# A change to a kernel

A Trainium2 kernel in raw Bass. Each change is traced through the code before it is run; then its result is given, and at the end why.

## The inputs

From the reference program:

~~~python
kernel_name = 'mk_recurrent_d2_jaxref_r8_e56ce1'
~~~

The reference program's inputs, by name, type and shape:

~~~text
L0_attn_x: float32 [4, 512, 128]
L0_attn_Wq: float32 [128, 128]
L0_attn_Wk: float32 [128, 128]
L0_attn_Wv: float32 [128, 128]
L0_attn_Wo: float32 [128, 128]
L0_attn_bo: float32 [128]
L0_attn_lambda_q1: float32 [8]
L0_attn_lambda_k1: float32 [8]
L0_attn_lambda_q2: float32 [8]
L0_attn_lambda_k2: float32 [8]
L0_attn_delta_gain: float32 [8]
L0_attn_cos_head_delta: float32 [8]
L0_attn_cos_logit_scale_raw: float32 []
L0_attn_subln_weight: float32 [16]
L0_ffn_Wqkv: float32 [384, 128]
L0_ffn_bqkv: float32 [384]
L0_ffn_Wo: float32 [128, 128]
L0_ffn_bo: float32 [128]
L0_ffn_g1: float32 [128]
L0_ffn_be1: float32 [128]
L0_ffn_g2: float32 [128]
L0_ffn_be2: float32 [128]
L0_ffn_Wg: float32 [8, 128]
L0_ffn_W1: float32 [8, 128, 512]
L0_ffn_b1: float32 [8, 512]
L0_ffn_W2: float32 [8, 512, 128]
L0_ffn_b2: float32 [8, 128]
L1_attn_in_proj_w: float32 [4, 512, 128]
L1_attn_conv_w: float32 [4, 256, 4]
L1_attn_conv_b: float32 [4, 256]
L1_attn_x_proj_w: float32 [4, 40, 256]
L1_attn_dt_proj_w: float32 [4, 256, 8]
L1_attn_dt_proj_b: float32 [4, 256]
L1_attn_A_log: float32 [4, 256, 16]
L1_attn_D: float32 [4, 256]
L1_attn_out_proj_w: float32 [4, 128, 256]
L1_ffn_router_w: float32 [8, 128]
L1_ffn_rg: float32 [8, 128, 512]
L1_ffn_ru: float32 [8, 128, 512]
L1_ffn_rd: float32 [8, 512, 128]
L1_ffn_sg: float32 [128, 1024]
L1_ffn_su: float32 [128, 1024]
L1_ffn_sd: float32 [1024, 128]
~~~

## The kernel

This version passes the check below. Parts that the changes do not touch are left out, as marked.

~~~python
import concourse.bass as bass
from concourse import mybir
from contextlib import ExitStack
fp32 = mybir.dt.float32
bf16 = mybir.dt.bfloat16
u32 = mybir.dt.uint32
ALU = mybir.AluOpType
ACT = mybir.ActivationFunctionType
AX = mybir.AxisListType
P = 128
B, N, D = 4, 512, 128
T = B * N
# ... lines 13 to 32 left out
def build_stages(nc, A, out):
    keep = ExitStack()
    with keep:
        def sb(stack, name, shape, dtype=fp32):
            return stack.enter_context(nc.sbuf_tensor(name, shape, dtype))
# ... lines 38 to 53 left out
        with keep0:
# ... lines 55 to 402 left out
            with st2:
# ... lines 404 to 438 left out
                sem = lambda name: st2.enter_context(nc.semaphore(name))
# ... lines 440 to 444 left out
                s_cst, s_ones, s_cum, s_rk, s_rows, s_zf, s_scat, s_dch = map(sem, ("consts2", "ones_ready2", "counts_ready", "ranks2", "rows_known2", "rows_cleared2", "scattered2", "vector_steps2"))
# ... lines 446 to 454 left out
                with nc.Block() as block:
# ... lines 456 to 469 left out
                    def _(sp):
# ... lines 471 to 485 left out
                        def turn(q, more):
# ... lines 487 to 506 left out
                    def _(pool):
# ... lines 508 to 535 left out
                        def turn(q, more):
                            for k in range(PER):
                                if k == 2 and more:
                                    pool.wait_ge(s_pvd, unit(q, 4))
                                    copy_v(q * 2 + 2, 0)
                                pool.wait_ge(s_dn, blk(q, k + 1))
                                gather_weights(q, q * PER + (k + AHEAD), k % 2, k + AHEAD)
                            if more:
                                pool.wait_ge(s_pvd, unit(q, 8))
                                copy_v(q * 2 + 3, 1)
# ... lines 546 to 551 left out
                    def _(pe):
# ... lines 553 to 608 left out
                        def turn(q, u):
                            pe.wait_ge(s_pvs, unit(q, u + 1))
                            for t in range(4):
                                last = nc.tensor.transpose(bank_pv[:, P * t:P * t + P], pvs[:, P * t:P * t + P], ident[:, :])
                            last.then_inc(s_pvt, 1)
# ... lines 614 to 746 left out
            with st3:
# ... lines 748 to 763 left out
                sem = lambda name: st3.enter_context(nc.semaphore(name))
# ... lines 765 to 886 left out
        with st4:
# ... lines 888 to 924 left out
            sem = lambda name: st4.enter_context(nc.semaphore(name))
# ... lines 926 to 935 left out
            with nc.Block() as block:
                @block.sync
                def _(sp):
# ... lines 939 to 961 left out
                    def turn(q, more):
                        for i in range(2):
                            if more:
                                sp.wait_ge(s_tc, at(q, 2, i + 1))
                                sp.wait_ge(s_clr, 1)
                                load_rows(q * 2 + (2 + i), i)
                            sp.wait_ge(s_ec, at(q, 2, i + 1))
                            sp.wait_ge(s_clr, 1)
                            for k in range(3):
                                n = min(P, CAP - P * k)
                                sp.dma_start(eo_dram[bass.ds((q * 2 + i) * CAP + P * k, n), :], eo[0:n, i, k, :]).then_inc(s_es[i], 16)
                            if more:
                                load_weights(q * 2 + (2 + i), i)
# ... lines 975 to 1000 left out
                def _(pe):
                    for s in (s_gu, s_od, s_tp, s_gu8, s_ed):
                        pe.sem_inc(s, LEAD)
                    mm = nc.tensor.matmul
# ... lines 1005 to 1061 left out
                def _(act):
# ... lines 1063 to 1067 left out
                    nc.scalar.activation(pr[:, :, :], pr[:, :, :], ACT.Exp).then_inc(s_e4, 1)
                    act.preload_act_table(ACT.Silu)
                    with act.Fori(0, 4) as c:
# ... lines 1071 to 1075 left out
                        nc.scalar.activation(GATE[:, bass.ds(c * 4, 4), :], o_bank[:, :, :], ACT.Copy).then_inc(s_oc, 1)
                    def keep_rows(q, i):
                        act.wait_ge(s_tp, at(q, 2, i + 1))
                        act.wait_ge(s_ed, at(q, 2, i - 1))
                        nc.scalar.activation(xgT[:, i, :], x_bank[:, 0:CAP], ACT.Copy).then_inc(s_tc, 1)
                    def experts(q, more):
                        for i in range(2):
# ... lines 1083 to 1094 left out
                            nc.scalar.activation(eo[0:CAP - 2 * P, i, 2, :], e_bank[0:CAP - 2 * P, 2, :], ACT.Copy).then_inc(s_ec, 1)
# ... lines 1096 to 1169 left out
        with st5:
            UN = 32
            DR, HR, MR, KR = 8, 8, 8, 4
            DIRECT = 3
            y_bank = [st5.enter_context(nc.psum_tensor(f"y_bank{i}", [P, 512], fp32)) for i in range(2)]
            dbx = [st5.enter_context(nc.psum_tensor(f"dbx{i}", [P, 512], fp32)) for i in range(3)]
            slots = st5.enter_context(nc.psum_tensor("slots", [P, 3, 512], fp32))
            slot = [slots[:, i, :] for i in range(3)]
            dt_dram = nc.dram_tensor("dt_turn", [2, 256, 512], fp32).ap()
# ... lines 1179 to 1189 left out
            dtr = sb(st5, "dtr", [P, 2, 8, 512])
            scaled = sb(st5, "scaled", [P, 2, 4, 8, 4, 32])
            Cc = sb(st5, "Cc", [P, 5, 512])
            Bb = sb(st5, "Bb", [P, 2, 512])
            BT = sb(st5, "BT", [P, 2, 4, 16])
            xc = sb(st5, "xc", [P, 2, 2, 512])
            du = sb(st5, "du", [P, 2, 2, 512])
            spread = sb(st5, "spread_sb", [P, 4, P])
            zs = sb(st5, "zs", [P, 2, 2, 512])
            dt = sb(st5, "dt", [P, 2, 512])
            duT = sb(st5, "duT", [P, 2, 4, 256])
            dbc = sb(st5, "dbc", [41, 512])
            dec = sb(st5, "decay", [P, DR, 512])
            hs = sb(st5, "hs", [P, HR, 512])
            hcm = sb(st5, "hcm", [P, MR, 512])
# ... lines 1205 to 1220 stand in the diff
            for p in range(UN):
                units.append((DIRECT, p // 4) if p % 4 == 3 else main[len(units) - p // 4])
            place = {x: p for p, x in enumerate(units)}
            order_in_main = {x: m for m, x in enumerate(main)}
            at = lambda l, n, per, k: l * (4 * per) + (per * n + k)
            by_parity = lambda l, n, per: l * (2 * per) + per * (n // 2 + 1)
            def wait(engine, semaphore, value):
                if not (isinstance(value, int) and value <= 0):
                    engine.wait_ge(semaphore, value)
            bank_of = [p % 3 for p in range(6)] + [0, 1] + [p % 3 for p in range(24)]
            freed_by = lambda p: max([q for q in range(p) if bank_of[q] == bank_of[p]] + [q - UN for q in range(UN) if bank_of[q] == bank_of[p]])
            first = lambda l, b: isinstance(l, int) and l == 0 and b == 0
# ... lines 1233 to 1241 left out
            with nc.Block() as block:
                @block.sync
                def _(sp):
                    def turn(semaphore, value):
                        if not (isinstance(value, int) and value <= 0):
                            sp.wait_ge(semaphore, value)
                            sp.sem_inc(s_turn, 1)
# ... lines 1249 to 1251 left out
                    def load_z_part(l):
                        sp.dma_start(w_in[:, 256:512], A["w_in"][bass.ds(l, 1), :, 256:512].rearrange("o p e -> p (o e)")).then_inc(s_wz, 16)
                    def load_pre(l):
                        one = lambda x: x[bass.ds(l, 1)]
                        sp.dma_start(w_xp[:, :, :], one(A["w_xp"]).rearrange("o p k e -> p (o k) e")).then_inc(s_wpre, 16)
                        sp.dma_start(w_dt[0:8, :], one(A["w_dt"]).rearrange("o p e -> p (o e)")).then_inc(s_wpre, 16)
                        sp.dma_start(w_dt[40:41, :].rearrange("o (h p) -> o h p", p=P), one(A["pre_cols"])[:, :, 2:4].rearrange("o p h -> o h p"), allow_slow_non_contiguous=True).then_inc(s_wpre, 16)
                        sp.dma_start(pre_cols[:, :], one(A["pre_cols"]).rearrange("o p e -> p (o e)")).then_inc(s_wpre, 16)
                    def load_post(l):
                        sp.dma_start(w_out[:, :, :], A["w_out"][bass.ds(l, 1)].rearrange("o p k e -> p (o k) e")).then_inc(s_wpost, 16)
                    def store_bc(l, n):
                        turn(s_dbc, at(l, n, 1, 1))
                        sp.dma_start(bc_dram[n % 2], dbc[8:40, :]).then_inc(s_bst, 16)
                        turn(s_bst, at(l, n, 16, 16))
# ... lines 1266 to 1268 left out
                    def spread_direct(l, n):
                        turn(s_hc, at(l, n - 1, UN, 0))
                        spread_rows(Bb[:, n % 2, :], n, 4 * DIRECT, s_c3[n % 2])
                        spread_rows(Cc[:, 3 + n % 2, :], n, 16 + 4 * DIRECT, s_c3[n % 2])
                    def spread_c(l, n, k):
                        turn(s_hc, at(l, n - 1, UN, weighed(k, 7)))
                        spread_rows(Cc[:, k, :], n, 16 + 4 * k, s_cb[k])
# ... lines 1276 to 1293 stand in the diff
                        if b == 0:
                            turn(s_wc, l * 4 + 4)
                            load_x_part(l + 1)
                        if b == 3:
                            turn(s_z, at(l, 3, 2, 2))
# ... lines 1299 to 1303 left out
                        if b == 2:
                            turn(s_dtp, at(l, 3, 2, 2))
                            load_pre(l + 1)
                        if b == 0 and not first(l, b):
                            turn(s_op, at(l, 0, 1, 0))
                            load_post(l)
                        spread_c(l, b + 1, 1)
                    sp.wait_ge(s_zero, 1)
                    load_pre(0)
                    sp.dma_start(a_all[:, :, :], A["a_log"]).then_inc(s_cst, 16)
                    sp.dma_start(d_all[:, :, :], A["d_col"].rearrange("l p h -> p l h")).then_inc(s_cst, 16)
                    sp.dma_start(fold[:, :], A["fold"]).then_inc(s_cst, 16)
                    sp.dma_start(spread[:, :, :], A["spread"]).then_inc(s_cst, 16)
# ... lines 1317 to 1324 stand in the diff
                        step(0, b)
                    with sp.Fori(1, 4) as l:
                        for b in range(4):
                            step(l, b)
                    sp.wait_ge(s_cb[0], 64 * 17)
# ... lines 1330 to 1337 stand in the diff
                def _(pool):
                    nc.gpsimd.memset(w_dt[:, :], 0.0).then_inc(s_zero, 1)
# ... lines 1340 to 1343 left out
                    def scale_by_b(l, n, x):
                        j, kk = x % 4, x // 4
                        if x == 0:
                            wait(pool, s_bx, at(l, n - 1, UN, last_of(2) + 1))
                            pool.wait_ge(s_bt, at(l, n, 1, 1))
                            pool.wait_ge(s_dut, at(l, n, 1, 1))
                            pool.sem_inc(s_turn, 1)
                        nc.gpsimd.tensor_scalar(scaled[:, (n + 1) % 2, kk, :, j, :], duT[:, n % 2, kk, :].rearrange("p (g c) -> p g c", c=32),
                                                BT[:, n % 2, kk, 4 + j:5 + j], 1.0, ALU.mult, ALU.mult).then_inc(s_k[1], 1)
                    def weigh(l, b, p):
                        k, g = units[p]
                        pool.wait_ge(s_sc, at(l, b, UN, p + 1))
                        if k == DIRECT:
                            wait(pool, s_fk, at(l, b, 2, g // 4))
                            if g == 0:
                                pool.wait_ge(s_c3[b % 2], by_parity(l, b, 128))
                            nc.gpsimd.tensor_tensor(hck[:, g % KR, :], hs[:, p % HR, :], Cc[:, 3 + b % 2, :], ALU.mult).then_inc(s_hc, 1)
                        else:
                            m, q = order_in_main[k, g], place[k, g - 1]
                            if m % 4 == 1:
                                wait(pool, s_fm, at(l, b, 6, m // 4 - 1))
# ... lines 1365 to 1368 left out
                    def make_tap(l, tap):
# ... lines 1370 to 1372 left out
                        nc.gpsimd.tensor_tensor(w_tap[:, tap, :], w_in[:, 0:256], conv_row[:, tap, :], ALU.mult).then_inc(s_wc, 1)
                    def step(l, b):
                        for p in range(UN):
                            if units[p][0] == DIRECT or units[p][1] % 2 == 1:
                                weigh(l, b, p)
                            if p < 4:
                                for x in range(4 * p, 4 * p + 4) if first(l, b) else (8 + 2 * p, 9 + 2 * p):
                                    scale_by_b(l, b, x)
                            if first(l, b) and p in (4, 6, 8, 10):
                                gather(12 + (p - 4) // 2)
                            if p >= 28:
                                for x in (2 * (p - 28), 2 * (p - 28) + 1):
                                    scale_by_b(l, b + 1, x)
# ... lines 1386 to 1395 stand in the diff
                        for b in range(4):
                            step(l, b)
                @block.tensor
                def _(pe):
                    mm = nc.tensor.matmul
                    def xi(l, n, h, taps, dst=slot):
                        if taps[0] == 0:
                            if h == 1:
                                pe.wait_ge(s_wc, layer(l, n) * 4 + 4)
                                if n >= 4:
                                    pe.wait_ge(s_out, at(l, n - 4, 1, 1))
                                else:
                                    wait(pe, s_out, at(l, n, 1, 1) - 4)
                                if dst is slot:
                                    wait(pe, s_dut, at(l, n, 1, 0))
                        for d in taps:
                            last = mm(dst[h][:, d:512], w_tap[:, 3 - d, P * h:P * h + P], XT[:, n % 4, 0:512 - d], start=(d == 0), stop=(d == 3))
                        if taps[-1] == 3:
                            last.then_inc(s_xi, 1)
                    def z(l, n, h):
                        wait(pe, s_wz, layer(l, n) * 16)
                        pe.wait_ge(s_dut, at(l, n, 1, 1))
                        if h == 1:
                            wait(pe, s_out, at(l, n, 1, -1))
                        elif not first(l, n):
                            pe.wait_ge(s_xc, at(l, n + 1, 2, 2))
                        e = 256 + P * h
                        mm(slot[2 * h][:, :], w_in[:, e:e + P], XT[:, n % 4, :], start=True, stop=True).then_inc(s_z, 1)
                    def x_proj(l, n, h):
                        if h == 0:
                            if not first(l, n):
                                pe.wait_ge(s_zs, at(l, n - 1, 1, 1))
                            pe.wait_ge(s_xc, at(l, n, 2, 2))
                            pe.wait_ge(s_wpre, layer(l, n) * 64 + 64)
                        last = mm(slot[2][0:40, :], w_xp[:, h, :], xc[:, n % 2, h, :], start=(h == 0), stop=(h == 1))
                        if h == 1:
                            last.then_inc(s_xp, 1)
                    def turn_b(l, n):
                        pe.wait_ge(s_dbc, at(l, n, 1, 1))
                        for kk in range(4):
                            last = mm(slot[2][:, 40 * kk:40 * kk + 40], dbc[0:40, P * kk:P * kk + P], ident[0:40, 0:40], start=True, stop=True)
# ... lines 1437 to 1443 stand in the diff
                            pe.wait_ge(s_bt, at(l, n, 1, 1))
                            wait(pe, s_out, at(l, n - 1, 1, 0))
                        else:
                            pe.wait_ge(s_dtc, at(l, n, 1, 2))
                        pe.wait_ge(s_dun, at(l, n, 2, h + 1))
                        for kk in range(4):
                            last = nc.tensor.transpose(slot[2 * h][:, P * kk:P * kk + P], du[:, n % 2, h, P * kk:P * kk + P], ident[:, :])
                        last.then_inc(s_dup, 1)
                    def out_proj(l, b, h):
                        if h == 0:
                            if not (isinstance(l, int) and (l, b) == (3, 3)):
                                pe.wait_ge(s_bt, at(l, b, 1, 3))
                            wait(pe, s_out, at(l, b, 1, 0))
                            pe.wait_ge(s_yv, at(l, b, 2, 2))
                            pe.wait_ge(s_wpost, l * 16 + (0 if b < 0 else 16))
                        last = mm(slot[2][:, :], w_out[:, h, :], zs[:, b % 2, h, :], start=(h == 0), stop=(h == 1))
                        if h == 1:
                            last.then_inc(s_op, 1)
                    def input_of(l, b, p):
                        k, g = units[p]
                        if g == 0:
                            if k == DIRECT:
# ... lines 1466 to 1471 stand in the diff
                        else:
                            for kk in range(4):
                                last = nc.tensor.transpose(dbx[bank_of[p]][:, P * kk:P * kk + P], scaled[:, (b + k) % 2, kk, g, :, :].rearrange("p j c -> p (j c)"), ident[:, :])
                            last.then_inc(s_bx, 1)
                    def start_y(l, b, h):
                        if h == 0:
                            pe.wait_ge(s_dd, l * 2 + 2)
                        wait(pe, s_yv, at(l, b, 2, h - 1))
                        for q in range(4):
                            c = slice(32 * q, 32 * q + 32)
                            last = mm(y_bank[h][c, :], d_diag[:, h, c], xc[:, b % 2, h, :], start=True, stop=False, tile_position=(0, 32 * q), skip_group_check=True)
                        last.then_inc(s_ys, 1)
                    def fold_quad(l, b, k, h):
                        pe.wait_ge(s_hc, at(l, b, UN, weighed(k, 4 * h + 3)))
                        for q in range(4):
                            g = 4 * h + q
                            src = hck[:, g % KR, :] if k == DIRECT else hcm[:, order_in_main[k, g] % MR, :]
                            last = mm(y_bank[h][32 * q:32 * q + 32, :], fold[:, :], src, start=False, stop=((k, h) in ((DIRECT - 1, 0), (DIRECT, 1))), tile_position=(0, 32 * q), skip_group_check=True)
                        last.then_inc(s_fk if k == DIRECT else s_fm, 1)
# ... lines 1491 to 1536 stand in the diff
                    for h in range(2):
                        x_proj(0, 0, h)
                    turn_b(0, 0)
                    for h in range(2):
                        dt_proj(0, 0, h)
# ... lines 1542 to 1556 stand in the diff
                        out_proj(3, 3, h)
                @block.scalar
                def _(act):
                    def silu_xi(l, n, src=slot):
                        act.wait_ge(s_wpre, layer(l, n) * 64 + 64)
                        wait(act, s_ys, at(l, n - 1, 2, 0))
# ... lines 1563 to 1565 left out
                    def silu_z(l, b):
                        wait(act, s_op, at(l, b, 1, -1))
                        act.wait_ge(s_z, at(l, b, 2, 2))
# ... lines 1569 to 1575 stand in the diff
                        wait(act, s_k[1], at(l, n - 1, 16, 0))
                        act.wait_ge(s_dup, at(l, n, 2, 2))
                        nc.scalar.activation(duT[:, n % 2, :, :].rearrange("p k (h c) -> p h k c", c=P), slots[:, 0:3:2, :].rearrange("p h (k c) -> p h k c", c=P), ACT.Copy).then_inc(s_dut, 1)
                    def copy_bt(l, n):
                        wait(act, s_k[1], at(l, n - 1, 16, 0))
# ... lines 1581 to 1587 stand in the diff
                        act.wait_ge(s_dun, at(l, n, 2, 2))
                        nc.scalar.activation(dt[:, :, :], slots[:, 0:2, :], ACT.Copy).then_inc(s_dtc, 1)
                    def copy_first_dt(h):
                        act.wait_ge(s_dun, h + 1)
                        nc.scalar.activation(dt[:, h, :], slot[h][:, :], ACT.Copy).then_inc(s_dtc, 1)
                    def exp_dt(l, n):
                        act.wait_ge(s_ab, at(l, n, 2, 1))
                        nc.scalar.activation(dt[:, :, :], dt[:, :, :], ACT.Exp, scale=-1.0).then_inc(s_ab, 1)
# ... lines 1596 to 1598 left out
                    def copy_out(l, b):
                        act.wait_ge(s_op, at(l, b, 1, 1))
                        nc.scalar.activation(XT[:, b % 4, :], slot[2][:, :], ACT.Copy).then_inc(s_out, 1)
                    def scale_by_b(l, n, k, x):
                        j, kk = x % 4, x // 4
                        if x == 0:
                            if k == 0:
                                wait(act, s_bx, at(l, n - 1, UN, last_of(1) + 1))
                                act.wait_ge(s_bt, at(l, n, 1, 1))
                                act.wait_ge(s_dut, at(l, n, 1, 1))
                            else:
                                act.wait_ge(s_bx, at(l, n, UN, last_of(0) + 1))
                        nc.scalar.activation(scaled[:, (n + k) % 2, kk, :, j, :], duT[:, n % 2, kk, :].rearrange("p (g c) -> p g c", c=32),
                                             ACT.Copy, scale=BT[:, n % 2, kk, 4 * k + j:4 * k + j + 1]).then_inc(s_k[k], 1)
# ... lines 1613 to 1631 stand in the diff
                        n = b + 1
                        if b == 0:
                            a_of_layer(l)
                        for w in range(UN):
                            decay(l, b, w)
                            if w == 0 and not first(l, b):
# ... lines 1638 to 1668 stand in the diff
                    copy_bt(0, 0)
                    abs_dt(0, 0)
                    exp_dt(0, 0)
                    log_dt(0, 0)
                    for h in range(2):
# ... lines 1674 to 1685 stand in the diff
                    act.preload_act_table_set("natural_log_exp_and_others")
                    for b in range(4):
                        step(0, b)
                    with act.Fori(1, 4) as l:
                        for b in range(4):
                            step(l, b)
# ... lines 1692 to 1698 stand in the diff
                    def make_dt(l, n, h):
                        if h == 0:
                            dve.wait_ge(s_ln, at(l, n, 1, 1))
                        nc.vector.scalar_tensor_tensor(slot[h][:, :], slot[h][:, :], 0.0, dt[:, h, :], ALU.max, ALU.add).then_inc(s_dt, 1)
                    def make_du(l, n, h):
                        if h == 0:
                            wait(dve, s_bx, at(l, n - 1, UN, 0))
                        dve.wait_ge(s_dt, at(l, n, 2, h + 1))
                        dve.wait_ge(s_xc, at(l, n, 2, 2))
                        TT(du[:, n % 2, h, :], slot[h][:, :], xc[:, n % 2, h, :], ALU.mult).then_inc(s_dun, 1)
# ... lines 1709 to 1714 left out
                    def mix(b):
                        dve.wait_ge(s_gath[b], 16 * 2 * 4)
                        for i in range(2):
                            for t in range(4):
                                row = GATE[:, 4 * b + t, :]
                                last = nc.vector.scalar_tensor_tensor(row, back[:, b, i, t, :], share[:, i, 4 * b + t:4 * b + t + 1], row, ALU.mult, ALU.add)
                            last.then_inc(s_fin, 1)
                            dve.wait_ge(s_fin, 2 * b + i + 1)
                    def times_b(l, b, g):
                        p = place[DIRECT, g]
                        if g == 0:
                            dve.wait_ge(s_c3[b % 2], by_parity(l, b, 128))
                        dve.wait_ge(s_bx, at(l, b, UN, p + 1))
                        TT(dbx[bank_of[p]][:, :], dbx[bank_of[p]][:, :], Bb[:, b % 2, :], ALU.mult).then_inc(s_mul, 1)
                    def scan(l, b, p):
                        k, g = units[p]
                        dve.wait_ge(s_dec, at(l, b, UN, p + 1))
                        if k == DIRECT:
# ... lines 1733 to 1735 left out
                        wait(dve, s_hc, at(l, b, UN, hc_after[p - HR] if p >= HR else hc_after[p - HR + UN] - UN))
                        nc.vector.tensor_tensor_scan(hs[:, p % HR, :], dec[:, p % DR, :], dbx[bank_of[p]][:, :], 0.0, ALU.mult, ALU.add).then_inc(s_sc, 1)
                    def step(l, b):
                        n = b + 1
                        for u in range(UN):
# ... lines 1741 to 1763 stand in the diff
                        for b in range(4):
                            step(l, b)
                    for h in range(2):
                        gate_y(3, 3, h)
        st6 = ExitStack()
        with st6:
            X = sb(st6, "X6", [P, NT, D])
            bank = [st6.enter_context(nc.psum_tensor(f"s6_bank{i}", [P, 4, D], fp32)) for i in range(4)]
            sem = lambda name: st6.enter_context(nc.semaphore(name))
            s_g6 = sem("gate_ready")
            s_t6, s_r6, s_o6 = map(sem, ("s_by_token", "x_steps", "x_transfers"))
# ... lines 1775 to 1802 left out
def laid_out(i):
# ... lines 1804 to 1810 left out
    spread = np.stack([(np.arange(128)[:, None] == 32 * j + part[None] % 32) for j in range(4)], 1).astype(np.float32)
    a = {
# ... lines 1813 to 1832 left out
        "spread": spread, "fold": np.tile(np.eye(32, dtype=np.float32), (4, 1)),
# ... lines 1834 to 1850 left out
~~~

## The check

Each version is built for the chip and then run in the instruction-level simulator with its race detector on. The run must end, and the outputs must be finite and agree with the reference within bounds. A version can fail by a data race, a semaphore race, a deadlock, NaN or inf, wrong values, a read of memory that it has not written, or a refusal by the build. The simulator fills memory that was never written with NaN and refuses most reads of bytes that still belong to an earlier tile. The race detector takes semaphore waits and drains, with what follows from them, as order. Queue order serves between TensorE's matmuls and transposes, except in the row-tile case below; on another engine it does not order a compute instruction's write after an earlier compute instruction's read, whatever the distance. It also counts as data races, when nothing orders them, two engines on one PSUM bank and 32-partition quadrant, reads included; two matmuls from different row tiles of one tiling mode into one bank and quadrant; and two Pool instructions in which different Q7 cores both read or both write the same 16 partitions, the cores being counted from each operand's start partition. A wait on an engine's compute instruction covers its earlier compute instructions. Most reads of SBUF or PSUM bytes last written under another tensor's name are refused, padding included.

## Change 1, to the kernel above

~~~diff
--- before.py
+++ after.py
@@ -1205,16 +1205,16 @@
             hck = sb(st5, "hck", [P, KR, 512])
             back = dtr[:, 1, :, :].rearrange("p (b i) (t d) -> p b i t d", i=2, d=D)
             sem = lambda name: st5.enter_context(nc.semaphore(name))
-            s_cst, s_wpre, s_wpost, s_wz, s_zero, s_neg = map(sem, ("consts5", "pre_weights", "post_weights", "z_weights", "w_dt_cleared", "a_steps"))
+            s_cst, s_wpre, s_wpost, s_wz, s_zero = map(sem, ("consts5", "pre_weights", "post_weights", "z_weights", "w_dt_cleared"))
             s_xi, s_z, s_xp, s_btp, s_dtp, s_dup, s_op = map(sem, ("xi_in_psum", "z_in_psum", "xproj_in_psum", "bT_in_psum", "dt_in_psum", "duT_in_psum", "out_in_psum"))
             s_xc, s_zs, s_dbc, s_dut, s_bt, s_ab, s_ln, s_out = map(sem, ("xc_ready", "zs_ready", "dbc_ready", "duT_ready", "bT_ready", "abs_and_exp_ready", "softplus_log", "x_of_layer"))
-            s_ac, s_dd = map(sem, ("a_and_d_of_layer", "d_diag_ready"))
+            s_ac, s_dd = map(sem, ("a_negated_and_of_layer", "d_diag_ready"))
             s_dt, s_dtc, s_dun, s_yv = map(sem, ("dt_in_psum_ready", "dt_copied", "du_ready", "yv_ready"))
             s_k = [sem(f"scaled_by_b{k}") for k in range(3)]
             s_bx, s_mul, s_dec, s_sc, s_hc, s_ys, s_fm, s_fk = map(sem, ("dbx_in_psum", "dbx_times_b", "decay_ready", "scan_done", "hc_ready", "y_started", "hcm_folded", "hck_folded"))
             s_bst, s_dst, s_cb, s_c3 = sem("bc_stored"), sem("dt_stored"), [sem(f"c_spread{k}") for k in range(3)], [sem(f"b3_c3_spread{i}") for i in range(2)]
             s_dtr = [sem(f"dt_spread{i}") for i in range(2)]
-            s_gz, s_fin, s_turn, s_one = map(sem, ("rows_cleared5", "mixture_steps", "turns_taken", "ones_row"))
+            s_gz, s_fin, s_turn, s_dsp, s_dcp = map(sem, ("ones_and_rows_cleared", "mixture_steps", "turns_taken", "first_dt_spread", "first_dtr_ready"))
             s_gath = [sem(f"rows_back{b}") for b in range(B)]
             main = [(k, g) for k in range(DIRECT) for g in range(8)]
             units = []
@@ -1276,18 +1276,12 @@
                     def spread_dt(l, n):
                         turn(s_dtc, at(l, n, 1, 2))
                         sp.dma_start(dt_dram[n % 2].rearrange("(h p) t -> p h t", p=P), dt[:, :, :]).then_inc(s_dst, 16)
-                        turn(s_dst, at(l, n, 16, 32))
+                        turn(s_dst, at(l, n, 16, 0))
                         turn(s_dec, at(l, n - 1, UN, 0))
                         if first(l, n - 1):
                             turn(s_fin, 8)
                         for j in range(4):
                             sp.dma_start(dtr[32 * j:32 * j + 32, n % 2, :, :], dt_dram[n % 2].rearrange("(g c) t -> c g t", c=32)).then_inc(s_dtr[n % 2], 16)
-                    def spread_first_dt(h):
-                        turn(s_dtc, h + 1)
-                        sp.dma_start(dt_dram[0, P * h:P * h + P, :], dt[:, h, :]).then_inc(s_dst, 16)
-                        turn(s_dst, 16 * h + 16)
-                        for j in range(4):
-                            sp.dma_start(dtr[32 * j:32 * j + 32, 0, 4 * h:4 * h + 4, :], dt_dram[0, P * h:P * h + P, :].rearrange("(g c) t -> c g t", c=32)).then_inc(s_dtr[h], 16)
                     def step(l, b):
                         if not first(l, b):
                             spread_c(l, b, 2)
@@ -1317,8 +1311,6 @@
                     load_post(0)
                     store_bc(0, 0)
                     spread_direct(0, 0)
-                    for h in range(2):
-                        spread_first_dt(h)
                     for k in range(DIRECT):
                         spread_c(0, 0, k)
                     for b in range(4):
@@ -1330,8 +1322,8 @@
                     sp.wait_ge(s_cb[1], 64 * 17)
                     sp.wait_ge(s_cb[2], 64 * 16)
                     sp.wait_ge(s_c3[0], 128 * 9)
-                    sp.wait_ge(s_dtr[0], 64 * 9)
-                    sp.wait_ge(s_dtr[1], 64 * 9)
+                    sp.wait_ge(s_dtr[0], 64 * 8)
+                    sp.wait_ge(s_dtr[1], 64 * 8)
                     sp.wait_ge(s_wz, 16 * 4)
                     sp.wait_ge(s_wpre, 64 * 5)
                 @block.gpsimd
@@ -1386,10 +1378,16 @@
                             if b == 2 and p in (6, 8, 10, 12):
                                 make_tap(l, (p - 6) // 2)
                     for b in range(3):
-                        pool.wait_ge(s_gz, b + 1)
+                        pool.wait_ge(s_gz, b + 2)
                         for t in range(4 * b, 4 * b + 4):
                             gather(t)
-                    pool.wait_ge(s_gz, 4)
+                        if b == 1:
+                            pool.wait_ge(s_bt, 1)
+                            pool.wait_ge(s_dut, 1)
+                            for x in range(10, 16):
+                                nc.gpsimd.tensor_scalar(scaled[:, 0, x // 4, :, x % 4, :], duT[:, 0, x // 4, :].rearrange("p (g c) -> p g c", c=32),
+                                                        BT[:, 0, x // 4, x % 4:x % 4 + 1], 1.0, ALU.mult, ALU.mult).then_inc(s_k[0], 1)
+                    pool.wait_ge(s_gz, 5)
                     for b in range(4):
                         step(0, b)
                     with pool.Fori(1, 4) as l:
@@ -1437,7 +1435,7 @@
                         last.then_inc(s_btp, 1)
                     def dt_proj(l, n, h):
                         pe.wait_ge(s_dbc, at(l, n, 1, 1))
-                        pe.wait_ge(s_one, 1)
+                        pe.wait_ge(s_gz, 1)
                         mm(slot[h][:, :], w_dt[:, P * h:P * h + P], dbc[:, :], start=True, stop=True).then_inc(s_dtp, 1)
                     def turn_du(l, n, h):
                         if h == 1:
@@ -1466,6 +1464,8 @@
                                 pe.wait_ge(s_dun, at(l, b, 2, 2))
                             else:
                                 pe.wait_ge(s_k[k], at(l, b, 16, 16))
+                        if first(l, b) and p == 0:
+                            pe.wait_ge(s_dcp, 8)
                         wait(pe, s_sc, at(l, b, UN, freed_by(p) + 1))
                         if k == DIRECT:
                             mm(dbx[bank_of[p]][:, :], spread[:, g % 4, :], du[:, b % 2, g // 4, :], start=True, stop=True).then_inc(s_bx, 1)
@@ -1491,46 +1491,44 @@
                     def step(l, b):
                         n = b + 1
                         for v in range(UN):
-                            input_of(l, b, v)
                             if v == 0 and not first(l, b):
                                 z(l, b, 0)
-                            if v in (3, 4):
-                                x_proj(l, n, v - 3)
-                            if v == 6:
+                            input_of(l, b, v)
+                            if v in (1, 2):
+                                x_proj(l, n, v - 1)
+                            if v == 4:
                                 turn_b(l, n)
-                            if v in (7, 8):
-                                dt_proj(l, n, v - 7)
+                            if v in (5, 6):
+                                dt_proj(l, n, v - 5)
                             if not first(l, b):
-                                if v == 5:
+                                if v == 0:
+                                    fold_quad(l, b - 1, 2, 0)
+                                if v == 7:
                                     fold_quad(l, b - 1, 2, 1)
-                                if v == 6:
+                                if v == 8:
                                     fold_quad(l, b - 1, DIRECT, 1)
-                                if v in (13, 14):
-                                    out_proj(l, b - 1, v - 13)
-                            if v in (10, 11):
-                                start_y(l, b, v - 10)
-                            if v == 12:
+                                if v in (14, 15):
+                                    out_proj(l, b - 1, v - 14)
+                            if v in (10, 12):
+                                start_y(l, b, (v - 10) // 2)
+                            if v == 13:
                                 fold_quad(l, b, 0, 0)
-                            if v in (15, 16):
-                                turn_du(l, n, v - 15)
-                            if v == 17:
+                            if v == 16:
                                 fold_quad(l, b, 0, 1)
+                            if v in (17, 18):
+                                turn_du(l, n, v - 17)
+                            if v == 19:
+                                fold_quad(l, b, DIRECT, 0)
                             if v == 20:
-                                fold_quad(l, b, DIRECT, 0)
-                            if v == 21:
                                 fold_quad(l, b, 1, 0)
-                            if v in (18, 19, 22, 23):
-                                tap = (18, 19, 22, 23).index(v)
-                                xi(l, b + 2, 1, (tap,))
-                            if v in (24, 25, 28, 29):
-                                tap = (24, 25, 28, 29).index(v)
-                                xi(l, b + 2, 0, (tap,))
-                            if v == 27:
+                            if v in (21, 22, 23, 24):
+                                xi(l, b + 2, 1, (v - 21,))
+                            if v in (25, 27, 28, 29):
+                                xi(l, b + 2, 0, ((25, 27, 28, 29).index(v),))
+                            if v == 26:
                                 fold_quad(l, b, 1, 1)
                             if v == 30:
                                 z(l, n, 1)
-                            if v == 31:
-                                fold_quad(l, b, 2, 0)
                     every = (0, 1, 2, 3)
                     for h in (1, 0):
                         xi(0, 0, h, every)
@@ -1542,15 +1540,20 @@
                     xi(0, 1, 1, every, y_bank)
                     for h in range(2):
                         turn_du(0, 0, h)
+                    pe.wait_ge(s_cst, 64)
+                    for g in range(8):
+                        pe.wait_ge(s_dtc, g // 4 + 1)
+                        wait(pe, s_dcp, g - 2)
+                        mm(dbx[g % 3][:, :], spread[:, g % 4, :], dt[:, g // 4, :], start=True, stop=True).then_inc(s_dsp, 1)
                     xi(0, 1, 0, every, y_bank)
                     for h in (1, 0):
                         z(0, 0, h)
-                    pe.wait_ge(s_cst, 64)
                     for b in range(4):
                         step(0, b)
                     with pe.Fori(1, 4) as l:
                         for b in range(4):
                             step(l, b)
+                    fold_quad(3, 3, 2, 0)
                     fold_quad(3, 3, 2, 1)
                     fold_quad(3, 3, DIRECT, 1)
                     for h in range(2):
@@ -1569,7 +1572,7 @@
                         nc.scalar.activation(zs[:, b % 2, :, :], slots[:, 0:3:2, :], ACT.Silu).then_inc(s_zs, 1)
                     def copy_dbc(l, n):
                         wait(act, s_bst, at(l, n, 16, 0))
-                        act.wait_ge(s_one, 1)
+                        act.wait_ge(s_gz, 1)
                         act.wait_ge(s_xp, at(l, n, 1, 1))
                         nc.scalar.activation(dbc[0:40, :], slot[2][0:40, :], ACT.Copy).then_inc(s_dbc, 1)
                     def copy_dut(l, n):
@@ -1581,7 +1584,7 @@
                         act.wait_ge(s_btp, at(l, n, 1, 1))
                         nc.scalar.activation(BT[:, n % 2, :, :], slot[2][:, 0:160].rearrange("p (k c) -> p k c", c=40)[:, :, 8:24], ACT.Copy).then_inc(s_bt, 1)
                     def abs_dt(l, n):
-                        wait(act, s_dst, at(l, n, 16, 16) if not first(l, n) else 0)
+                        wait(act, s_dst, at(l, n - 1, 16, 0))
                         act.wait_ge(s_dtp, at(l, n, 2, 2))
                         nc.scalar.activation(dt[:, :, :], slots[:, 0:2, :], ACT.Abs).then_inc(s_ab, 1)
                     def copy_dt(l, n):
@@ -1613,19 +1616,19 @@
                     def d_of_layer(l):
                         wait(act, s_ys, at(l, 0, 2, 0))
                         nc.scalar.activation(d_cur[:, :], d_all[:, bass.ds(l, 1), :].rearrange("p l h -> p (l h)"), ACT.Copy).then_inc(s_ac, 1)
-                        act.wait_ge(s_ac, l * 2 + 2)
+                        act.wait_ge(s_ac, l * 2 + 4)
                         for h in range(2):
                             nc.scalar.activation(d_diag[:, h, :], ident[:, :], ACT.Copy, scale=d_cur[:, h:h + 1]).then_inc(s_dd, 1)
                     def a_of_layer(l):
                         wait(act, s_dec, at(l, 0, UN, 0))
                         nc.scalar.activation(a_cur[:, :], a_all[:, bass.ds(l, 1), :].rearrange("p l u -> p (l u)"), ACT.Copy).then_inc(s_ac, 1)
-                        act.wait_ge(s_ac, l * 2 + 1)
+                        act.wait_ge(s_ac, l * 2 + 3)
                     def decay(l, b, p):
                         k, g = units[p]
-                        if p == 0:
-                            act.wait_ge(s_dtr[b % 2], by_parity(l, b, 64) + 64 * (b % 2))
-                        if first(l, b) and (k, g) == (0, 4):
-                            act.wait_ge(s_dtr[1], 64)
+                        if first(l, b):
+                            act.wait_ge(s_dcp, g + 1)
+                        elif p == 0:
+                            act.wait_ge(s_dtr[b % 2], by_parity(l, b, 64) - 64 * (1 - b % 2))
                         wait(act, s_sc, at(l, b, UN, p - DR + 1))
                         nc.scalar.activation(dec[:, p % DR, :], dtr[:, b % 2, g, :], ACT.Exp, scale=a_cur[:, 4 * g + k:4 * g + k + 1]).then_inc(s_dec, 1)
                     def step(l, b):
@@ -1638,31 +1641,31 @@
                                 silu_xi(l, n)
                                 silu_z(l, b)
                                 act.preload_act_table_set("natural_log_exp_and_others")
-                            if b == 0 and w == 3:
+                            if b == 0 and w == 6:
                                 d_of_layer(l)
+                            if w == 3:
+                                copy_dbc(l, n)
                             if w == 5:
-                                copy_dbc(l, n)
+                                copy_bt(l, n)
                             if w == 8:
-                                copy_bt(l, n)
-                            if w == 11:
                                 abs_dt(l, n)
-                            if w == 12:
+                            if w == 9:
                                 exp_dt(l, n)
-                            if w == 13:
+                            if w == 10:
                                 log_dt(l, n)
-                            if w == 17:
+                            if w == 15:
                                 copy_dt(l, n)
-                            if w == 19:
+                            if w == 18 and not first(l, b):
+                                copy_out(l, b - 1)
+                            if w == 21:
                                 copy_dut(l, n)
                             if w in last_scales:
                                 for x in last_scales[w]:
                                     scale_by_b(l, b, 2, x)
-                            if w == 16 and not first(l, b):
-                                copy_out(l, b - 1)
                             if 22 <= w < 30:
                                 for x in (2 * (w - 22), 2 * (w - 22) + 1):
                                     scale_by_b(l, n, 0, x)
-                    last_scales = {14: (0, 1, 2), 15: (3, 4, 5), 16: (6, 7), 17: (8, 9), 18: (10, 11), 19: (12, 13), 21: (14, 15)}
+                    last_scales = {12: (0, 1), 13: (2, 3), 14: (4, 5), 16: (6, 7), 17: (8, 9), 19: (10, 11, 12), 20: (13, 14, 15)}
                     silu_xi(0, 0)
                     act.preload_act_table_set("natural_log_exp_and_others")
                     copy_dbc(0, 0)
@@ -1674,12 +1677,12 @@
                         copy_first_dt(h)
                     act.wait_ge(s_cst, 64)
                     flat = a_all[:, :, :].rearrange("p l u -> p (l u)")
-                    nc.scalar.activation(flat, flat, ACT.Exp).then_inc(s_neg, 1)
-                    act.wait_ge(s_neg, 1)
-                    nc.scalar.activation(flat, flat, ACT.Copy, scale=-1.0).then_inc(s_neg, 1)
-                    act.wait_ge(s_neg, 2)
+                    nc.scalar.activation(flat, flat, ACT.Exp).then_inc(s_ac, 1)
+                    act.wait_ge(s_ac, 1)
+                    nc.scalar.activation(flat, flat, ACT.Copy, scale=-1.0).then_inc(s_ac, 1)
+                    act.wait_ge(s_ac, 2)
                     copy_dut(0, 0)
-                    for x in range(8):
+                    for x in range(10):
                         scale_by_b(0, 0, 0, x)
                     silu_xi(0, 1, y_bank)
                     silu_z(0, 0)
@@ -1692,7 +1695,7 @@
                     copy_out(3, 3)
                 @block.vector
                 def _(dve):
-                    nc.vector.memset(dbc[32:41, :], 1.0).then_inc(s_one, 1)
+                    nc.vector.memset(dbc[32:41, :], 1.0).then_inc(s_gz, 1)
                     for b in range(B):
                         nc.vector.memset(back[:, b, :, :, :], 0.0).then_inc(s_gz, 1)
                     TT = nc.vector.tensor_tensor
@@ -1741,23 +1744,22 @@
                             if u % 4 == 3:
                                 times_b(l, b, u // 4)
                             scan(l, b, u)
-                            if u == 7 and not first(l, b):
+                            if u == 8 and not first(l, b):
                                 for h in range(2):
                                     gate_y(l, b - 1, h)
-                            if u in (11, 12):
-                                make_dt(l, n, u - 11)
-                                make_du(l, n, u - 11)
+                            if u in (9, 10):
+                                make_dt(l, n, u - 9)
+                                make_du(l, n, u - 9)
                             if first(l, b) and u in (4, 15):
                                 mix(2 if u == 4 else 3)
-                    mix(0)
                     for h in range(2):
                         make_dt(0, 0, h)
                         make_du(0, 0, h)
-                    mix(1)
-                    dve.wait_ge(s_dut, 1)
-                    for x in range(8, 16):
-                        nc.vector.tensor_scalar(scaled[:, 0, x // 4, :, x % 4, :], duT[:, 0, x // 4, :].rearrange("p (g c) -> p g c", c=32),
-                                                BT[:, 0, x // 4, x % 4:x % 4 + 1], 1.0, ALU.mult, ALU.mult).then_inc(s_k[0], 1)
+                    for g in range(8):
+                        dve.wait_ge(s_dsp, g + 1)
+                        nc.vector.tensor_copy(dtr[:, 0, g, :], dbx[g % 3][:, :]).then_inc(s_dcp, 1)
+                    for b in range(2):
+                        mix(b)
                     for b in range(4):
                         step(0, b)
                     with dve.Fori(1, 4) as l:
~~~

### Trace

1. Hunks in order.
- Semaphores: `s_neg` and `s_one` go, their work moving to `s_ac` and `s_gz`; `s_dsp` and `s_dcp` are new.
- SP: `spread_first_dt` goes; the `s_dst` wait and final `s_dtr` totals drop.
- Pool: `s_gz` thresholds rise by one; it scales x = 10..15 of `scaled[:, 0]`.
- PE: `s_cst` wait moves up; eight spread matmuls into `dbx`; `step` is re-timed, with `fold_quad(.., 2, 0)` deferred to the next step.
- ACT: `s_dst`, `s_ac` and decay waits change; x = 0..9; `step` is re-timed.
- DVE: copies `dbx` into `dtr[:, 0]`; both mixes come later; gate at u=8, make_dt/make_du at 9 and 10.

2. `s_gz`: DVE increments 1 for `dbc[32:41]`, then 2..5 for `back` blocks 0..3. Pool waits b+2 = 2, 3, 4, then 5. `copy_dbc` and `dt_proj` wait 1. One FIFO engine makes every increment, so value 1 can only be the ones row. Counts agree.

3. `s_ac`: Exp gives 1, negation 2; layer 0 gives 3 and 4, layer l gives 2l+3 and 2l+4. `a_of_layer` (w=0) precedes `d_of_layer` (w=6), matching both waits. All increments come from ACT.

4. `s_dst`: the first store is now n=1. `at(0,1,16,0)` = 16, n=2 gives 32, and layer l at n=1 gives 64l+16. `abs_dt` waits `at(l,n-1,16,0)`: 0 at n=1, 16 at n=2, covering the earlier store's read of `dt`. But at n=1 what holds `abs_dt` off the spread matmuls reading `dt`? `s_dtp` >= 4 comes from `dt_proj(0,1)`, later in the PE queue, and a wait covers earlier ones.

5. `s_dtr`: n=1,3,..,15 raise `s_dtr[1]` by 64 each, n=2,..,16 raise `s_dtr[0]`. Decay waits: b=1: 64; b=2: 128-64 = 64; b=3: 128; (1,0): 192-64 = 128, which is n=2 and n=4. Totals 64*8 each. Right.

6. Spread matmuls: `spread[:, g % 4, :]` against `dt[:, g // 4, :]` puts row 32g+c on partition 32j+c, the rows the old DMA delivered; the DIRECT path uses the same selector on `du`, beside the same `dec`. `part` is set in a left-out line. `dt` is guarded by `s_dtc` >= g//4+1, `spread` by `s_cst` >= 64 (four printed loads). Bank reuse: g=3 waits `s_dcp` 1, g=7 waits 5, the copy of g=4. `input_of(0,0,0)` waits 8 before touching `dbx`. The DVE copy is fp32 PSUM to SBUF, legal.

7. `dtr[:, 0]`: ACT waits `s_dcp` g+1 per unit. The DMA for n=2 waits `s_dec` 32, all of block 0's decays, which follow the copies. `back` lies in `dtr[:, 1]`; DMA n=1 still waits `s_fin` 8.

8. Start-up cycle? Pool gathers blocks 0 and 1, then waits `s_bt` and `s_dut`. `copy_dut(0,0)` needs `turn_du`, which needs `s_dun` 2 and `s_dtc` 2. DVE now reaches `make_du` without a mix, and the spread copies need only PE. mix(0) and mix(1) need gathers issued before Pool's new waits. mix(2), inside the step at u=4, needs the later ones. Open ended, no loop. The body of `gather` is left out.

9. `scaled[:, 0]`: ACT x 0..9, Pool 10..15. They share kk=2, but j=0,1 against j=2,3, disjoint 32-element runs. 10+6 = 16 increments meet `s_k[0]` >= 16. Could ACT's next-block increments (w>=22) fill in for Pool's? decay(22) needs `s_sc` 15, hence inputs after the 16, so no. Later reuse of `BT`/`duT` waits `s_k[1]`, whose Pool instructions follow these six. Partitions all start at 0, so the Q7 cores keep their own.

10. Slot 2 over a step b, n=b+1: z(.,1) at the previous v=30; `x_proj` v=1,2 after `s_zs` and `s_xc`; `turn_b` v=4 after `s_dbc`; `out_proj(b-1)` v=14,15 after `s_bt` b+2, which is `copy_bt(n)`; `turn_du` h=1 v=18 after `s_out` 4l+b, `copy_out(b-1)` at w=18; `z(n,1)` v=30 after `s_dut` of n. Each reader is waited on.

11. Slots 0 and 1: `z(b,0)` waits `s_xc` of n, so `silu_xi` has read slot 0. `dt_proj` v=5,6 follows the `s_zs` and `s_xc` waits. `turn_du` h=0 v=17 waits `s_dtc` and `s_dun`. xi at v=21 waits `s_dut` 4l+b+2, i.e. `copy_dut(n)`, freeing slot 0 before v=25; slot 1's last reader is `copy_dt`, before that.

12. Does z before `input_of` at v=0 cycle? ACT's `silu_xi` follows decay(0), which needs `s_sc` 25 of the previous step and that step's DMA. Prior inputs are all issued. No cycle.

13. ACT/PE pairing: w=3 `copy_dbc` against v=2; w=5 against v=4; w=8 against v=6, whose input needs scan 3; w=15 needs DVE u=10; w=18 against v=15; w=21 against v=18. PE v=17 needs w=15, v=18 needs w=18, v=21 needs w=21 and `s_k[2]`, finished at w=20. `last_scales` lists 0..15 once, starting w=12 after `s_bx` 10, and (0,7) is p=9. decay(21) needs scan 13 only. All advance.

14. Folds: `s_fm` order is (0,0) v13, (0,1) v16, (1,0) v20, (1,1) v26, (2,0) next v0, (2,1) next v7. Pool m=1 (p=1) waits five of the previous block: met at v=0. m=5 (p=6) waits six: v=7. m=9 (p=12): v13; m=13 (p=17): v16; m=17 (p=22): v20; m=21 (p=28): v26. DIRECT g=0 at p=3 waits the previous `s_fk`, at v=8. PE reaches v=8 needing scan 6, whose hs slot needs only previous-block work. No loop. `y_bank[0]` stops with (2,0), `y_bank[1]` with DIRECT, as flagged.

15. Gate at u=8 follows scan(8), which needs Pool p=1 only; PE v=8 gives the last fold after input 8. `start_y` v=10 and 12 wait `s_yv` 2b-1 and 2b. d_diag is ready at w=6. `gate_y`'s own waits are left out. The first `silu_xi` from `y_bank` is covered by `x_proj`'s `s_xc` wait.

16. Tail: `fold_quad(3,3,2,0)` is added before (2,1), so six folds close block 15. `s_op` and `s_out` calls keep their number.

17. Ranking: no fault found. The riskiest new access is the start-up use of `dbx` as a staging ring; `wait(pe, s_dcp, g - 2)` and `pe.wait_ge(s_dcp, 8)` close it. Second is the shared `s_k[0]` count, closed by step 9. Unseen `gather` and `gate_y` waits are the residual risk. The forecast is that the version will pass.

Verdict before the run: it passes the check (chance of passing: 80 in 100).

### Result

The version passed the check. It also gave the right result on a Trainium2 chip.

## Why change 1 passed

A near version deadlocked:

~~~text
DeadlockException: Deadlock detected!
simulate(): machine quiescent with 10 timeline(s) still parked — deadlock:
  The program has branches, so an instruction said to be still to come may never run.
  Core 0: PE is stuck at I-8145 (Matmult, kernel.py:1421): xc_ready (Sem210) is 34 and must be >= 36. Everything found on this core that adds to it has run; ACT I-9436 (Activation, kernel.py:1566) is the last in program order.
[cut]
~~~

From that version to this one (the hunks that bear on the fault; 10 others are left out):

~~~diff
--- before.py
+++ after.py
@@ -1492,4 +1492,6 @@
                         n = b + 1
                         for v in range(UN):
+                            if v == 0 and not first(l, b):
+                                z(l, b, 0)
                             input_of(l, b, v)
                             if v in (1, 2):
@@ -1526,6 +1528,6 @@
                             if v == 26:
                                 fold_quad(l, b, 1, 1)
-                            if v in (30, 31):
-                                z(l, n, 31 - v)
+                            if v == 30:
+                                z(l, n, 1)
                     every = (0, 1, 2, 3)
                     for h in (1, 0):
~~~

The easiest place to break is PE's `z(l, b, 0)`, the only z half that waits for the next block's `silu_xi`: `pe.wait_ge(s_xc, at(l, n + 1, 2, 2))`. ACT issues `silu_xi` for blocks 0 and 1 at start-up and for blocks 2 to 16 in its fifteen steps that are not the first. That makes 17 calls at two increments each, so `s_xc` ends at 34.

The near version ran both halves for the next block with `if v in (30, 31): z(l, n, 31 - v)`. In step (3,3), n = 4, the half with h = 0 waits for `at(3, 5, 2, 2)` = 36. No instruction supplies that, and the message says so: "xc_ready (Sem210) is 34 and must be >= 36", with everything that adds to it already run.

The passing version leaves only `z(l, n, 1)` at v = 30 and issues `z(l, b, 0)` at v = 0 under `not first(l, b)`. The largest demand is then `at(3, 4, 2, 2)` = 34. ACT's `silu_xi` at w = 0 meets it: its preceding `decay` waits for 25 scans of the previous block and for the `s_dtr` DMA, and PE issued the inputs of both earlier. So placing z before `input_of` closes no cycle. The last `z(3, 4, 1)` takes no `s_xc` wait. The deciding rule, that a wait needs enough increments, comes from the code and the message.

The trace in hindsight. The forecast was right. Step 12 came nearest: it showed that z ahead of `input_of` closes no cycle at a middle trip. Steps 10 to 12 never totalled `s_xc`, and the last trip, where 34 is needed and 34 is supplied, was not run by hand; that count was the real margin. Steps 8 and 15 rested on the left-out bodies of `gather` and `gate_y`, step 6 on `part`. The pass shows that those lines raised no failure in the simulated run, and the separate chip run gave the right result.

To carry over. When a pipelined call is moved across a step boundary and its wait names the following block, compute the awaited value in the final step and compare it with the producer's total increments.
